# A change to a kernel

A Trainium2 kernel in raw Bass. Each change is traced through the code before it is run; then its result is given, and at the end why.

## The inputs

From the reference program:

~~~python
kernel_name = 'mk_gnn_preln_d1_gnn_r32_d9c630'
~~~

The reference program's inputs, by name, type and shape:

~~~text
x: float32 [500, 256]
src: int32 [16500]
dst: int32 [16500]
edge_attr_128: float32 [16500, 128]
edge_weight: float32 [16500]
L0_gnn_w1: float32 [256, 64]
L0_gnn_b1: float32 [64]
L0_gnn_kw1: float32 [128, 32]
L0_gnn_kb1: float32 [32]
L0_gnn_kw2: float32 [32, 4160]
L0_gnn_kb2: float32 [4160]
L0_gnn_w2: float32 [64, 256]
L0_gnn_b2: float32 [256]
L0_gnn_g_in: float32 [256]
L0_gnn_be_in: float32 [256]
L0_gnn_m_in: float32 [256]
L0_gnn_v_in: float32 [256]
L0_gnn_g_msg: float32 [64]
L0_gnn_be_msg: float32 [64]
L0_gnn_m_msg: float32 [64]
L0_gnn_v_msg: float32 [64]
L0_gnn_g_upd: float32 [64]
L0_gnn_be_upd: float32 [64]
L0_gnn_m_upd: float32 [64]
L0_gnn_v_upd: float32 [64]
L0_gnn_g_out: float32 [256]
L0_gnn_be_out: float32 [256]
L0_gnn_m_out: float32 [256]
L0_gnn_v_out: float32 [256]
~~~

## The kernel

This version passes the check below. Parts that the changes do not touch are left out, as marked.

~~~python
import concourse.bass as bass
from concourse import mybir
from contextlib import ExitStack
N, D, E, H, KH, DE = 500, 256, 16500, 64, 32, 128
P = 128
TILES = -(-E // P)
QT = 4
HT = QT // 2
GQ = 4
GT = QT * GQ
GROUPS = TILES // GT
assert TILES == GROUPS * GT + 1
FQUADS = GROUPS * GQ
QUADS = FQUADS + 1
PAIRS = 2 * FQUADS + 1
HALVES = 4
# ... lines 17 to 29 stand in the diff
    fp32, bf16, fp16, i32, u32 = (mybir.dt.float32, mybir.dt.bfloat16, mybir.dt.float16, mybir.dt.int32,
                                  mybir.dt.uint32)
    ALU = mybir.AluOpType
    ACT = mybir.ActivationFunctionType
    AX = mybir.AxisListType
    ds = bass.ds
    table = nc.dram_tensor("m_table", (2 * N, P), fp32).ap()
    with ExitStack() as ctx:
        def sb(name, shape, dt=fp32):
            return ctx.enter_context(nc.sbuf_tensor(name, shape, dt))
        def pb(name, shape, dt=fp32):
            return ctx.enter_context(nc.psum_tensor(name, shape, dt))
        def sem(name):
            return ctx.enter_context(nc.semaphore(name))
        xs = sb("xs", [NP, 2, 2, D])
        srcb = sb("srcb", [P, FQUADS * HT * P], fp16)
        srce = sb("srce", [P, TILES], i32)
        dste = sb("dste", [P, TILES], i32)
        tile_i = sb("tile_i", [P, TILES], i32)
        we = sb("we", [P, TILES])
        ea = sb("ea", [P, LEAD + 1, GT * P])
        ea_last = sb("ea_last", [P, P])
        w1s = sb("w1s", [P, 2, H])
        kw1s = sb("kw1s", [P, KH])
        kbd = sb("kbd", [P, CA, P])
        w2s = sb("w2s", [P, D])
# ... lines 56 to 62 stand in the diff
        sd = sb("sd", [P, 4])
        rs = sb("rs", [P, 4])
        nt = sb("nt", [P, 4])
        scl = sb("scl", [P, 4])
        bia = sb("bia", [P, 4])
        varo = sb("varo", [P, D])
        sdo = sb("sdo", [P, D])
        rso = sb("rso", [P, D])
        nto = sb("nto", [P, D])
        w2e = sb("w2e", [P, D])
        xb = sb("xb", [NP, 2, 2, D])
        st = sb("st", [NP, NC, 6])
        mv = sb("mv", [NP, NC, 2])
        lv = sb("lv", [NP, NC])
        lsd = sb("lsd", [NP, NC])
        lrs = sb("lrs", [NP, NC])
        lnt = sb("lnt", [NP, NC])
        lnb = sb("lnb", [NP, NC])
        h = sb("h", [NP, NC, D])
        lit = sb("lit", [P, 2, N])
        mt = sb("mt", [H, N])
        m3 = sb("m3", [NP, NC, 3, H], bf16)
        mrem = sb("mrem", [NP, NC, H])
        mrem2 = sb("mrem2", [NP, NC, H])
        mtab = sb("mtab", [NP, NC, 2, P])
        nid = sb("nid", [P, NC])
        par_i = sb("par_i", [P, TILES], i32)
        tpar_i = sb("tpar_i", [P, TILES], i32)
        par = sb("par", [P, TILES, 2])
        src2 = sb("src2", [P, TILES], i32)
        base = sb("base", [P, TILES])
        half_f = sb("half_f", [1, TILES + 3])
        half_i = sb("half_i", [1, TILES + 3], i32)
        rel = sb("rel", [P, TILES])
        off = sb("off", [P, TILES])
        off2 = sb("off2", [P, TILES])
# ... lines 99 to 129 stand in the diff
        h_ready = sem("h_ready")
        hT_ready = sem("hT_ready")
        li_ready = sem("li_ready")
        z_ready = sem("z_ready")
        mt_ready = sem("mt_ready")
        mT_ready = sem("mT_ready")
        m3_ready = sem("m3_ready")
        mtab_ready = sem("mtab_ready")
        table_sent = sem("table_sent")
        consts_ready = sem("consts_ready")
        bad_ready = sem("bad_ready")
        badsum_ready = sem("badsum_ready")
# ... lines 142 to 147 stand in the diff
        onehot_ready = sem("onehot_ready")
        front_done = sem("front_done")
        sm_ready = sem("sm_ready")
        rhs_ready = sem("rhs_ready")
        back_done = sem("back_done")
        prod_ready = sem("prod_ready")
        added = sem("added")
        sweep_done = sem("sweep_done")
        u_done = sem("u_done")
        updt_ready = sem("updt_ready")
        rows_ready = sem("rows_ready")
        w2e_ready = sem("w2e_ready")
        out_mm = sem("out_mm")
# ... lines 161 to 166 stand in the diff
            missed = eng.value_load(flag[0:1, 0:1], min_val=0, max_val=P)
            with eng.If(missed > 0):
                with eng.Fori(1, SWEEPS + 1) as s:
                    eng.wait_ge(sweep_done, s)
                    sweep(s)
                eng.wait_ge(sweep_done, SWEEPS + 1)
            eng.end_ifs()
# ... lines 174 to 200 stand in the diff
                sp.wait_ge(out_ready, 2 * c + 2)
                sp.dma_start(rows_of[:, c], outs[:, c]).then_inc(out_sent, 16)
# ... lines 203 to 232 stand in the diff
                            out=sg[:, slot, t, :], out_offset=None, in_=table,
                            in_offset=bass.IndirectOffsetOnAxis(ap=gfix[:, slot, t:t + 1].bitcast(u32), axis=0)
                        ).then_inc(gathered[slot], 16)
# ... lines 236 to 254 stand in the diff
                    gather(q)
                group(0, first=True)
                with pool.Fori(1, GROUPS - 1) as g:
                    group(g)
                group(GROUPS - 1, last=True)
# ... lines 260 to 272 stand in the diff
            act.wait_ge(scales_ready, 1)
            for c in range(NC):
                nc.scalar.activation(h[:, c, :], xs[:, c // 2, c % 2, :], ACT.Relu, scale=lrs[:, c:c + 1],
                                     bias=lnb[:, c:c + 1]).then_inc(h_ready, 1)
            act.wait_ge(scales_ready, 2)
            act.wait_ge(hT_ready, 1)
            for a in range(2):
                nc.scalar.activation(lit[:, a, :], pf[:, a, 0:N], ACT.Relu, scale=scl[:, a:a + 1],
                                     bias=bia[:, a:a + 1]).then_inc(li_ready, 1)
            act.wait_ge(z_ready, 1)
            nc.scalar.activation(mt[:], pa[0:H, 0, 0:N], ACT.Relu, scale=scl[0:H, 2:3],
                                 bias=bia[0:H, 2:3]).then_inc(mt_ready, 1)
# ... lines 285 to 294 stand in the diff
                        act.wait_ge(back_done, p0 + 2 * (qi - 1))
                    for t in range(HT):
                        for b in range(2):
                            ins = nc.scalar.activation(sm[:, pq, t, b, :], pf[:, pq, t * H:(t + 1) * H], ACT.Copy,
                                                       scale=par[:, ds(tile + t, 1), b])
                    ins.then_inc(sm_ready, 1)
                def take_products(qi, q, h, tiles=HT, first=False):
                    act.wait_ge(back_done, p0 + 2 * qi + (h + 1))
# ... lines 303 to 321 stand in the diff
            sweeps(act, sweep)
            act.wait_ge(u_done, 1)
            nc.scalar.activation(updt[:], pr[:, 0, 0:N // 2], ACT.Relu, scale=scl[:, 3:4],
                                 bias=bia[:, 3:4]).then_inc(updt_ready, 1)
        @block.vector
        def _(dve):
            done = [0]
            def step(ins):
                done[0] += 1
                ins.then_inc(dv, 1)
                dve.wait_ge(dv, done[0])
            def inverse_root(r, s, v, t):
                step(nc.vector.reciprocal(r, s))
                step(nc.vector.tensor_tensor(t, r, r, ALU.mult))
# ... lines 336 to 341 stand in the diff
            step(ins)
            for c in range(NC):
                ins = nc.vector.bn_aggr(mv[:, c, :], st[:, c, :])
            step(ins)
            step(nc.vector.tensor_scalar_add(lv[:], mv[:, :, 1], LN_EPS))
            dve.wait_ge(ld["cols"], 16)
            nc.vector.tensor_scalar_add(var[:], colp[:, 12:16], BN_EPS).then_inc(stats_ready, 1)
            dve.wait_ge(roots_ready, 1)
            dve.wait_ge(stats_ready, 1)
            inverse_root(lrs[:], lsd[:], lv[:], lnt[:])
            step(nc.vector.tensor_tensor(lnb[:], mv[:, :, 0], lrs[:], ALU.mult))
            nc.vector.tensor_scalar_mul(lnb[:], lnb[:], -1.0).then_inc(scales_ready, 1)
            inverse_root(rs[:], sd[:], var[:], nt[:])
            step(nc.vector.tensor_tensor(scl[:], colp[:, 0:4], rs[:], ALU.mult))
            step(nc.vector.tensor_copy(nt[:], colp[:, 8:12]))
            step(nc.vector.tensor_tensor(nt[:, 2:3], colp[:, 10:11], colp[:, 16:17], ALU.subtract))
            step(nc.vector.tensor_tensor(nt[:], nt[:], scl[:], ALU.mult))
            nc.vector.tensor_tensor(bia[:], colp[:, 4:8], nt[:], ALU.subtract).then_inc(scales_ready, 1)
# ... lines 360 to 370 stand in the diff
            step(nc.vector.tensor_copy(par[:, :, 1], par_i[:]))
            nc.vector.tensor_scalar(par[:, :, 0], par[:, :, 1], -1.0, 1.0, ALU.mult, ALU.add)
            nc.vector.tensor_scalar_mul(src2[:], srce[:], 2.0)
            step(nc.vector.tensor_single_scalar(tpar_i[:], tile_i[:], 1, op=ALU.bitwise_and))
            step(nc.vector.tensor_tensor(base[:], tile_i[:], tpar_i[:], ALU.subtract))
            step(nc.vector.tensor_scalar_mul(half_f[:, 0:TILES], base[0:1, :], 0.5))
            step(nc.vector.tensor_copy(half_i[:], half_f[:]))
            step(nc.vector.tensor_tensor(rel[:], dste[:], base[:], ALU.subtract))
            def slot_weights():
                for a in range(HALVES):
                    for b in range(2):
                        ins = nc.vector.scalar_tensor_tensor(out=wsel[:, :, b, a], in0=rel[:],
                                                             scalar=float(2 * a + b), in1=we[:],
                                                             op0=ALU.is_equal, op1=ALU.mult)
                return ins
            def half_weights():
                return nc.vector.tensor_tensor(wa[:], wsel[:, :, 0, :], wsel[:, :, 1, :], ALU.add)
            step(slot_weights())
            half_weights().then_inc(index_ready, 1)
            step(nc.vector.tensor_scalar_add(off[:], rel[:], -MID))
# ... lines 391 to 406 stand in the diff
            nc.vector.tensor_copy(mtab[:, :, 1, H:P], mp).then_inc(mtab_ready, 1)
            step(nc.vector.tensor_copy(m3[:, :, 0, :], mp))
            step(nc.vector.tensor_tensor(mrem[:], mp, m3[:, :, 0, :], ALU.subtract))
            step(nc.vector.tensor_copy(m3[:, :, 1, :], mrem[:]))
# ... lines 411 to 421 stand in the diff
            dve.wait_ge(cleared, 1)
            def sweep(s):
                f0, q0, p0, a0 = s * FQUADS, s * QUADS, s * PAIRS, s * TILES
                first_sweep = isinstance(s, int)
                def one_hot(qi, slot, chunks=range(NC), first=False):
                    if chunks[0] == 0 and not first:
                        dve.wait_ge(front_done, f0 + (qi - 3))
                    for c in chunks:
                        ins = nc.vector.tensor_scalar(oh[:, slot, c, :], srcb[0:NP, ds(qi * (HT * P), HT * P)],
                                                      nid[0:NP, c:c + 1], None, ALU.is_equal)
                    if chunks[-1] == NC - 1:
                        ins.then_inc(onehot_ready, 1)
                def outer(t0, qi, q, h, tiles=HT, first=False):
                    if h == 0:
                        dve.wait_ge(r_ready, q0 + (qi + 1))
                    if not first:
# ... lines 438 to 444 stand in the diff
                    dve.reg_load(regs[0:tiles], half_i[0:1, ds(t0, tiles)])
                    return [dve.snap(r, min_val=0, max_val=AW - HALVES) for r in regs[0:tiles]]
                def add(place, qi, q, t, first=False):
                    if t % HT == 0:
# ... lines 449 to 456 stand in the diff
                    for q in range(GQ):
                        qi, t0 = g * GQ + q, g * GT + q * QT
                        outers = 2 if not last or q < GQ - 2 else 1 if q == GQ - 2 else 0
                        one_hots = not last or q == 0
                        places = load_places(t0)
                        for t in range(QT):
                            add(places[t], qi, q, t, first and q == 0)
                            if t % HT == 0 and t // HT < outers:
                                outer(t0 + 2 * QT, qi + 2, q + 2, t // HT, HT if outers == 2 else 1)
# ... lines 466 to 472 stand in the diff
                    one_hot(q, q, first=True)
                for q in range(2):
                    for h in range(2):
# ... lines 476 to 482 stand in the diff
                    with dve.Fori(GROUPS - LEAD, GROUPS - 1) as g:
                        group(g)
                else:
                    with dve.Fori(1, GROUPS - 1) as g:
                        group(g)
                group(GROUPS - 1, last=True)
                add(load_places(TILES - 1, 1)[0], FQUADS, GQ, 0)
                dve.wait_ge(added, a0 + TILES)
            sweep(0)
            dve.sem_inc(sweep_done, 1)
            dve.wait_ge(flag_ready, 1)
            missed = dve.value_load(flag[0:1, 0:1], min_val=0, max_val=P)
            with dve.If(missed > 0):
                nc.vector.memset(am[:], 0.0)
                nc.vector.memset(base[:], float(-WIN))
                nc.vector.memset(half_f[:], float(-HALVES)).then_inc(win_step, 1)
                with dve.Fori(1, SWEEPS + 1) as s:
                    dve.wait_ge(sweep_done, s)
                    dve.wait_ge(win_step, s * 4 - 3)
                    nc.vector.tensor_scalar_add(half_f[:], half_f[:], float(HALVES))
                    nc.vector.tensor_scalar_add(base[:], base[:], float(WIN)).then_inc(win_step, 1)
# ... lines 504 to 512 left out
                    dve.sem_inc(sweep_done, 1)
            dve.end_ifs()
            dve.wait_ge(roots_ready, 2)
            inverse_root(rso[:], sdo[:], varo[:], nto[:])
            step(nc.vector.tensor_tensor(rso[:], rso[:], rowp[:, 0, :], ALU.mult))
            dve.wait_ge(ld["w2"], 32)
            nc.vector.tensor_tensor(w2e[:], w2s[:], rso[:], ALU.mult).then_inc(w2e_ready, 1)
            step(nc.vector.tensor_tensor(nto[:], rowp[:, 4, :], rowp[:, 2, :], ALU.subtract))
            step(nc.vector.tensor_tensor(nto[:], nto[:], rso[:], ALU.mult))
            step(nc.vector.tensor_tensor(nto[:], nto[:], rowp[:, 1, :], ALU.add))
            for c in range(NC):
                ins = nc.vector.tensor_tensor(xb[:, c // 2, c % 2, :], xs[:, c // 2, c % 2, :], nto[0:NP, :], ALU.add)
            step(ins)
            for c in range(NC):
                dve.wait_ge(out_mm, c + 1)
                nc.vector.tensor_tensor(outs[:, c // 2, c % 2, :], xb[:, c // 2, c % 2, :],
# ... lines 529 to 545 stand in the diff
                for a in range(2):
# ... lines 547 to 560 stand in the diff
                                          ident[0:H, 0:H])
            ins.then_inc(mT_ready, 1)
# ... lines 563 to 572 stand in the diff
                f0, q0, p0 = s * FQUADS, s * QUADS, s * PAIRS
                first_sweep = isinstance(s, int)
                def front(qi, slot, first=False):
                    pe.wait_ge(onehot_ready, f0 + (qi + 1))
                    if not first:
                        pe.wait_ge(sm_ready, f0 + (qi - 1))
                    pq = slot % 2
                    for t in range(HT):
                        for c in range(NC):
                            for part in range(3):
                                ins = nc.tensor.matmul(pf[:, pq, t * H:(t + 1) * H],
                                                       oh[:, slot, c, t * P:(t + 1) * P], m3[:, c, part, :],
                                                       start=c == 0 and part == 0, stop=c == NC - 1 and part == 2)
# ... lines 586 to 611 stand in the diff
                        if not (last and q == GQ - 1):
# ... lines 613 to 619 stand in the diff
                if first_sweep:
                    with pe.Fori(1, GROUPS - LEAD) as g:
                        group(g, edge=True)
                    with pe.Fori(GROUPS - LEAD, GROUPS - 1) as g:
                        group(g)
                else:
                    with pe.Fori(1, GROUPS - 1) as g:
                        group(g)
                group(GROUPS - 1, last=True)
# ... lines 629 to 638 stand in the diff
            pe.wait_ge(w2e_ready, 1)
            for c in range(2):
                for b in range(2):
                    nc.tensor.matmul(pa[0:NP, 2 * c + b, 0:D], updt[b * H:(b + 1) * H, c * NP:(c + 1) * NP],
                                     w2e[b * H:(b + 1) * H, :], start=True, stop=True).then_inc(out_mm, 1)
def kernel(x, src, dst, edge_attr_128, edge_weight, **params):
    import numpy as np
    import concourse.bacc as bacc
    from concourse import mybir as mb
    from concourse.bass_utils import run_bass_kernel_spmd
    p = {k[len("L0_gnn_"):]: np.asarray(v) for k, v in params.items()}
    src, dst, w = np.asarray(src), np.asarray(dst), np.asarray(edge_weight)
    pad = TILES * P - E
    src = np.concatenate([src, np.zeros(pad, src.dtype)])
    dst = np.concatenate([dst, np.repeat(dst[-1:], pad)])
    w = np.concatenate([w, np.zeros(pad, w.dtype)])
    kern = np.concatenate([p["kw2"], p["kb2"][None]]).reshape(C1, H + 1, H)
    wide = lambda v: np.concatenate([v, np.zeros(P - H, v.dtype)])
    twice = lambda v: np.concatenate([v, v])
    cols = [c for k in ("g", "be", "m", "v") for c in
            (p[k + "_in"][:P], p[k + "_in"][P:], wide(p[k + "_msg"]), twice(p[k + "_upd"]))] + [wide(p["b1"])]
    rows = [p[k + "_out"] for k in ("g", "be", "m", "v")] + [p["b2"], p["kb1"]]
    arrays = {
        "x": np.asarray(x),
        "src_row": src[:FQUADS * QT * P].reshape(FQUADS, 2, HT * P)[:, 1].reshape(1, -1),
        "src_col": src.reshape(TILES, P).T,
        "dst": dst.reshape(TILES, P).T,
        "tile_dst": dst[None, ::P],
        "w": w.reshape(TILES, P).T,
        "ea_t": np.concatenate([np.asarray(edge_attr_128), np.zeros((pad, DE), np.float32)]).T,
        "w1": p["w1"], "kw1": p["kw1"],
        "kmat": kern[:, 1:, :].transpose(2, 0, 1), "kmat0": kern[:, 0, :], "w2": p["w2"],
        "cols": np.stack(cols, axis=1), "rows": np.concatenate(rows)[None, :],
        "const": np.concatenate([np.eye(P), np.arange(P)[:, None]], axis=1).astype(np.float32),
# ... lines 673 to 676 left out
    args.append(nc.dram_tensor("out_x", (N, D), mb.dt.float32, kind="ExternalOutput").ap())
# ... lines 678 to 680 left out
~~~

## The check

Each version is built for the chip and then run in the instruction-level simulator with its race detector on. The run must end, and the outputs must be finite and agree with the reference within bounds. A version can fail by a data race, a semaphore race, a deadlock, NaN or inf, wrong values, a read of memory that it has not written, or a refusal by the build. The simulator fills memory that was never written with NaN and refuses most reads of bytes that still belong to an earlier tile.

## Change 1, to the kernel above

~~~diff
--- before.py
+++ after.py
@@ -17,13 +17,17 @@
 WIN = 2 * HALVES
 C1 = KH + 1
 RW = HALVES * C1
-TW = RW + 2 * HALVES
-CA = C1 + 2
+TW = RW + WIN
+ODD_B, MAIN, EVEN_B = 0, 2, C1 + 2
+CA = EVEN_B + 2
 AW = N // 2 + HALVES - 1
 NC, NP = 4, N // 4
 SWEEPS = -(-N // WIN)
-EARLY = 2
-LEAD = 3
+LEAD = 4
+BEFORE = LEAD + 1
+EDGE_STEPS = BEFORE + FQUADS - LEAD * GQ
+SRC_PARTS = (3 * GQ, 10, 10)
+assert sum(SRC_PARTS) == FQUADS
 BN_EPS = LN_EPS = 1e-5
 MID = (WIN - 1) / 2
 def gnn_kernel(nc, x, src_row, src_col, dst, tile_dst, w, ea_t, w1, kw1, kmat, kmat0, w2, cols, rows, const, out):
@@ -56,7 +60,6 @@
         colp = sb("colp", [P, 17])
         rowp = sb("rowp", [P, 5, D])
         kb1b = sb("kb1b", [P, KH])
-        kb1n = sb("kb1n", [P, KH])
         cst = sb("cst", [P, P + 1])
         ident, pcol = cst[:, 0:P], cst[:, P:P + 1]
         var = sb("var", [P, 4])
@@ -99,31 +102,34 @@
         worst = sb("worst", [P, 1])
         bad = sb("bad", [P, 1])
         ones = sb("ones", [P, 1])
+        root_of_one = sb("root_of_one", [P, 1])
         flag = sb("flag", [1, 1], i32)
         wsel = sb("wsel", [P, TILES, 2, HALVES])
         wa = sb("wa", [P, TILES, HALVES])
-        rsb = sb("rsb", [P, TILES, KH])
-        rq = sb("rq", [P, GQ, QT, C1])
+        rsb = sb("rsb", [P, TILES, C1])
+        rq = sb("rq", [P, GQ, QT, H])
         oh = sb("oh", [NP, GQ, NC, HT * P], bf16)
         sg = sb("sg", [P, GQ, HT, P])
         sm = sb("sm", [P, 2, HT, 2, H])
         gfix = sb("gfix", [P, GQ, HT], i32)
         rhs = sb("rhs", [P, 2, QT, C1, HALVES])
-        prod = sb("prod", [P, GQ, HT, TW])
+        prod = sb("prod", [P, GQ, HT * TW])
         am = sb("am", [P, CA, AW])
         updt = sb("updt", [P, N // 2])
-        outs = sb("outs", [NP, 2, 2, D])
+        outs = h[:].rearrange("p (c b) d -> p c b d", b=2)
         pf = pb("pf", [P, 2, 512])
         pr = pb("pr", [P, 2, 512])
         pa = pb("pa", [P, 4, 512])
-        ld = {k: sem("ld_" + k) for k in ("x", "src0", "src1", "srce", "dst", "tile", "w", "w1", "kw1", "k", "w2",
+        ld = {k: sem("ld_" + k) for k in ("x", "src0", "src1", "src2", "srce", "dst", "tile", "w", "w1", "kw1", "k", "w2",
                                           "cols", "rows", "kb1", "cst", "ea_last")}
-        ea_pre = [sem(f"ea_pre{i}") for i in range(LEAD)]
+        ea_first = [sem(f"ea_first{i}") for i in range(GQ)]
+        ea_pre = [sem(f"ea_pre{i}") for i in range(1, LEAD)]
         ea_in = [sem(f"ea_in{i}") for i in range(GQ)]
         gathered = [sem(f"gathered{i}") for i in range(GQ)]
         dv = sem("dv")
         win_step = sem("win_step")
         cleared = sem("cleared")
+        ones_ready = sem("ones_ready")
         stats_ready = sem("stats_ready")
         roots_ready = sem("roots_ready")
         scales_ready = sem("scales_ready")
@@ -142,6 +148,7 @@
         flag_ready = sem("flag_ready")
         index_ready = sem("index_ready")
         index_fixed = sem("index_fixed")
+        last_gather = sem("last_gather")
         edge_done = sem("edge_done")
         edge_taken = sem("edge_taken")
         r_ready = sem("r_ready")
@@ -161,6 +168,10 @@
         out_ready = sem("out_ready")
         out_sent = sem("out_sent")
         block = ctx.enter_context(nc.Block())
+        def steps_taken(qi, edge):
+            if not edge:
+                return EDGE_STEPS
+            return max(BEFORE + qi - 2, BEFORE) if isinstance(qi, int) else qi + (BEFORE - 2)
         def sweeps(eng, sweep):
             sweep(0)
             eng.wait_ge(flag_ready, 1)
@@ -174,27 +185,32 @@
         @block.sync
         def _(sp):
             sp.dma_start(xs[:], x.rearrange("(c p b) d -> p c b d", p=NP, b=2)).then_inc(ld["x"], 16)
+            sp.dma_start(kw1s[:], kw1).then_inc(ld["kw1"], 16)
             sp.dma_start(colp[:], cols).then_inc(ld["cols"], 16)
-            sp.dma_start(cst[:], const).then_inc(ld["cst"], 16)
-            sp.dma_start(kw1s[:], kw1).then_inc(ld["kw1"], 16)
+            for q in range(GQ):
+                sp.dma_start(ea[:, 0, q * QT * P:(q + 1) * QT * P],
+                             ea_t[:, q * QT * P:(q + 1) * QT * P]).then_inc(ea_first[q], 16)
             sp.dma_start(w1s[:], w1.rearrange("(a p) k -> p a k", p=P)).then_inc(ld["w1"], 16)
-            for g in range(LEAD):
-                sp.dma_start(ea[:, g, :], ea_t[:, g * GT * P:(g + 1) * GT * P]).then_inc(ea_pre[g], 16)
             sp.dma_start(ea_last[:], ea_t[:, (TILES - 1) * P:]).then_inc(ld["ea_last"], 16)
+            for g in range(1, LEAD):
+                sp.dma_start(ea[:, g, :], ea_t[:, g * GT * P:(g + 1) * GT * P]).then_inc(ea_pre[g - 1], 16)
             def load_quad(g, q):
                 col = g * (GT * P) + q * (QT * P)
                 sp.dma_start(ea[:, LEAD, q * QT * P:(q + 1) * QT * P],
                              ea_t[:, ds(col, QT * P)]).then_inc(ea_in[q], 16)
+            sp.wait_ge(table_sent, 16)
             for q in range(GQ):
                 load_quad(LEAD, q)
             sp.wait_ge(cleared, 2)
             for b in range(2):
-                sp.dma_start(kbd[b * H:(b + 1) * H, 0:C1, b * H:(b + 1) * H], kmat).then_inc(ld["k"], 16)
-                sp.dma_start(kbd[0:C1, C1 + b, b * H:(b + 1) * H], kmat0).then_inc(ld["k"], 16)
+                to = slice(b * H, (b + 1) * H)
+                sp.dma_start(kbd[to, MAIN:MAIN + C1, to], kmat).then_inc(ld["k"], 16)
+                sp.dma_start(kbd[0:C1, EVEN_B + b, to], kmat0).then_inc(ld["k"], 16)
+                sp.dma_start(kbd[H:H + C1, ODD_B + b, to], kmat0).then_inc(ld["k"], 16)
                 sp.dma_start(w2s[b * H:(b + 1) * H, :], w2).then_inc(ld["w2"], 16)
             with sp.Fori(LEAD, GROUPS - 1) as g:
                 for q in range(GQ):
-                    sp.wait_ge(edge_done, g * GQ + (q + 2))
+                    sp.wait_ge(edge_done, g * GQ + (q + (BEFORE - LEAD * GQ + 1)))
                     load_quad(g + 1, q)
             rows_of = out.rearrange("(c p b) d -> p c b d", p=NP, b=2)
             for c in range(2):
@@ -203,30 +219,24 @@
             sp.wait_ge(out_sent, 32)
         @block.gpsimd
         def _(pool):
-            half = LEAD * GQ * HT * P
-            pool.dma_start(srcb[:, 0:half], src_row[:, 0:half].to_broadcast([P, half])).then_inc(ld["src0"], 16)
-            pool.dma_start(srcb[:, half:],
-                           src_row[:, half:].to_broadcast([P, FQUADS * HT * P - half])).then_inc(ld["src1"], 16)
+            def load_src(part):
+                cols = slice(sum(SRC_PARTS[:part]) * HT * P, sum(SRC_PARTS[:part + 1]) * HT * P)
+                pool.dma_start(srcb[:, cols], src_row[:, cols].to_broadcast([P, SRC_PARTS[part] * HT * P])
+                               ).then_inc(ld[f"src{part}"], 16)
+            load_src(0)
             nc.gpsimd.memset(am[:], 0.0).then_inc(cleared, 1)
             nc.gpsimd.memset(kbd[:], 0.0).then_inc(cleared, 1)
             pool.wait_ge(consts_ready, 1)
             def sweep(s):
                 q0, p0 = s * QUADS, s * PAIRS
                 first_sweep = isinstance(s, int)
-                def fix_indices(t0, qi, slot, tiles=HT, first=False):
-                    if not first:
-                        pool.wait_ge(back_done, p0 + 2 * (qi - 3) - 1)
+                def fix_indices(t0, slot, tiles=HT):
                     nc.gpsimd.tensor_tensor(gfix[:, slot, 0:tiles], src2[:, ds(t0, tiles)], par_i[:, ds(t0, tiles)],
                                             ALU.add).then_inc(index_fixed, 1)
-                def make_r(t0, qi, slot, fixed, tiles=QT, first=False):
-                    if first_sweep:
-                        pool.wait_ge(edge_taken, QUADS if tiles == 1 else qi + 2)
+                def wait_to_gather(qi, first=False):
+                    pool.wait_ge(index_fixed, q0 + (qi + 1))
                     if not first:
-                        pool.wait_ge(back_done, p0 + 2 * (qi - 3))
-                    pool.wait_ge(index_fixed, q0 + fixed)
-                    nc.gpsimd.tensor_tensor(rq[:, slot, 0:tiles, 0:KH], rsb[:, ds(t0, tiles), :],
-                                            kb1b[:].unsqueeze(1).to_broadcast([P, tiles, KH]),
-                                            ALU.add).then_inc(r_ready, 1)
+                        pool.wait_ge(back_done, p0 + 2 * (qi - 4) + 1)
                 def gather(slot, tiles=HT):
                     for t in range(tiles):
                         pool.indirect_dma_start(
@@ -236,19 +246,20 @@
                 def group(g, first=False, last=False):
                     for q in range(GQ):
                         qi, t0 = g * GQ + q, g * GT + q * QT
-                        slot, tiles = (q + 3) % GQ, HT
-                        if last and q > 0:
-                            tiles = 1 if q == 1 else 0
-                        if tiles:
-                            fix_indices(t0 + 3 * QT, qi + 3, slot, tiles, first and q == 0)
-                        if not (last and q == GQ - 1):
-                            make_r(t0 + 2 * QT, qi + 2, (q + 2) % GQ, qi + 4 if tiles else QUADS,
-                                   1 if last and q == GQ - 2 else QT, first and q < 2)
-                        gather(slot, tiles)
-                for q in range(GQ - 1):
-                    fix_indices(q * QT, q, q, first=True)
-                for q in range(2):
-                    make_r(q * QT, q, q, GQ - 1, first=True)
+                        if last and q > 1:
+                            continue
+                        wait_to_gather(qi + 3, first and q == 0)
+                        if last and q == 1:
+                            pool.sem_inc(last_gather, 1)
+                        else:
+                            pool.wait_ge(gathered[q], s * (GROUPS * 16 * HT + 16 * (q == 0)) + (g + 1) * (16 * HT))
+                            fix_indices(t0 + GQ * QT, q, 1 if last else HT)
+                        gather((q + 3) % GQ, 1 if last and q == 1 else HT)
+                        if first and first_sweep and q < 2:
+                            load_src(q + 1)
+                for q in range(GQ):
+                    fix_indices(q * QT, q)
+                wait_to_gather(GQ - 1, first=True)
                 if first_sweep:
                     pool.wait_ge(table_sent, 16)
                 for q in range(GQ - 1):
@@ -260,13 +271,14 @@
             sweeps(pool, sweep)
         @block.scalar
         def _(act):
+            act.dma_start(cst[:], const).then_inc(ld["cst"], 16)
             act.dma_start(srce[:], src_col).then_inc(ld["srce"], 16)
             act.dma_start(dste[:], dst).then_inc(ld["dst"], 16)
             act.dma_start(tile_i[:], tile_dst.to_broadcast([P, TILES])).then_inc(ld["tile"], 16)
             act.dma_start(we[:], w).then_inc(ld["w"], 16)
             act.dma_start(kb1b[:], rows[:, 5 * D:].to_broadcast([P, KH])).then_inc(ld["kb1"], 16)
-            act.dma_start(rowp[:].rearrange("p a d -> p (a d)"),
-                          rows[:, 0:5 * D].to_broadcast([P, 5 * D])).then_inc(ld["rows"], 16)
+            act.wait_ge(ones_ready, 1)
+            nc.scalar.activation(root_of_one[:], ones[:], ACT.Sqrt)
             act.wait_ge(stats_ready, 1)
             nc.scalar.activation(lsd[:], lv[:], ACT.Sqrt)
             nc.scalar.activation(sd[:], var[:], ACT.Sqrt).then_inc(roots_ready, 1)
@@ -285,10 +297,19 @@
             act.wait_ge(mtab_ready, 1)
             act.dma_start(table.rearrange("(c p b2 b) k -> p c (b2 b k)", c=2, b2=2, b=2),
                           mtab[:].rearrange("p (c b2) b k -> p c (b2 b k)", c=2)).then_inc(table_sent, 16)
+            act.dma_start(rowp[:].rearrange("p a d -> p (a d)"),
+                          rows[:, 0:5 * D].to_broadcast([P, 5 * D])).then_inc(ld["rows"], 16)
             act.wait_ge(rows_ready, 1)
             nc.scalar.activation(sdo[:], varo[:], ACT.Sqrt).then_inc(roots_ready, 1)
             def sweep(s):
                 f0, p0, t0 = s * FQUADS, s * PAIRS, s * TILES
+                first_sweep = isinstance(s, int)
+                def take_r(tile, qi, slot, steps, tiles=QT, first=False):
+                    act.wait_ge(edge_taken, steps)
+                    if not first:
+                        act.wait_ge(back_done, p0 + 2 * (qi - 3))
+                    nc.scalar.activation(rq[:, slot, 0:tiles, 0:C1], rsb[:, ds(tile, tiles), :],
+                                         ACT.Relu).then_inc(r_ready, 1)
                 def place_messages(qi, tile, pq, first=False):
                     act.wait_ge(front_done, f0 + (qi + 1))
                     if not first:
@@ -303,19 +324,29 @@
                     if not first:
                         act.wait_ge(added, t0 + QT * (qi - 1))
                     slot = 2 * (q % 2) + h
-                    nc.scalar.copy(prod[:, slot, 0:tiles, :].rearrange("p t n -> p (t n)"),
-                                   pa[:, slot, 0:tiles * TW]).then_inc(prod_ready, 1)
-                def group(g, first=False, last=False):
+                    nc.scalar.copy(prod[:, slot, 0:tiles * TW], pa[:, slot, 0:tiles * TW]).then_inc(prod_ready, 1)
+                def group(g, first=False, last=False, edge=False):
                     for q in range(GQ):
                         qi, tile = g * GQ + q, g * GT + q * QT
                         if not (last and q == GQ - 1):
                             place_messages(qi + 1, tile + QT + HT, (q + 1) % 2, first and q == 0)
+                        if not (last and q == GQ - 1):
+                            take_r(tile + 2 * QT, qi + 2, (q + 2) % GQ, steps_taken(qi, edge),
+                                   1 if last and q == GQ - 2 else QT, first and q < 2)
                         for h in range(2):
                             take_products(qi, q, h, first=first and q < 2)
+                for q in range(2):
+                    take_r(q * QT, q, q, BEFORE, first=True)
                 place_messages(0, HT, 0, first=True)
-                group(0, first=True)
-                with act.Fori(1, GROUPS - 1) as g:
-                    group(g)
+                group(0, first=True, edge=first_sweep)
+                if first_sweep:
+                    with act.Fori(1, GROUPS - LEAD) as g:
+                        group(g, edge=True)
+                    with act.Fori(GROUPS - LEAD, GROUPS - 1) as g:
+                        group(g)
+                else:
+                    with act.Fori(1, GROUPS - 1) as g:
+                        group(g)
                 group(GROUPS - 1, last=True)
                 take_products(FQUADS, GQ, 0, 1)
             act.wait_ge(index_ready, 1)
@@ -336,6 +367,7 @@
                 step(nc.vector.tensor_tensor(t, t, v, ALU.mult))
                 step(nc.vector.tensor_scalar(t, t, -0.5, 1.5, ALU.mult, ALU.add))
                 step(nc.vector.tensor_tensor(r, r, t, ALU.mult))
+            nc.vector.memset(ones[:], 1.0).then_inc(ones_ready, 1)
             dve.wait_ge(ld["x"], 16)
             for c in range(NC):
                 ins = nc.vector.bn_stats(st[:, c, :], xs[:, c // 2, c % 2, :])
@@ -360,11 +392,10 @@
             dve.wait_ge(ld["cst"], 16)
             for c in range(NC):
                 nc.vector.tensor_scalar(nid[:, c:c + 1], pcol, 2.0, float(2 * NP * (c // 2) + c % 2), ALU.mult, ALU.add)
-            nc.vector.memset(ones[:], 1.0)
             nc.vector.memset(mtab[:], 0.0)
             nc.vector.memset(half_f[:], 0.0)
-            nc.vector.memset(pa[:, 2:4, 0:HT * TW], 0.0)
-            step(nc.vector.memset(rq[:, :, :, KH:C1], 1.0))
+            nc.vector.memset(rsb[:, :, KH:C1], 1.0)
+            step(nc.vector.memset(rq[:], 0.0))
             for k in ("srce", "dst", "tile", "w"):
                 dve.wait_ge(ld[k], 16)
             step(nc.vector.tensor_single_scalar(par_i[:], dste[:], 1, op=ALU.bitwise_and))
@@ -391,16 +422,14 @@
             step(nc.vector.tensor_tensor(off2[:], off[:], off[:], ALU.mult))
             step(nc.vector.reduce_max(worst[:], off2[:], AX.X))
             nc.vector.tensor_scalar(bad[:], worst[:], MID * MID + 0.5, None, ALU.is_gt).then_inc(bad_ready, 1)
+            dve.sem_inc(consts_ready, 1)
+            def take_edge_layer(t0, number, bank, tiles=QT):
+                dve.wait_ge(edge_done, number + 1)
+                nc.vector.tensor_tensor(
+                    rsb[:, ds(t0, tiles), 0:KH], pr[:, bank, 0:tiles * KH].rearrange("p (t c) -> p t c", c=KH),
+                    kb1b[:].unsqueeze(1).to_broadcast([P, tiles, KH]), ALU.add).then_inc(edge_taken, 1)
             dve.wait_ge(ld["kb1"], 16)
-            step(nc.vector.tensor_scalar_mul(kb1n[:], kb1b[:], -1.0))
-            dve.sem_inc(consts_ready, 1)
-            def take_edge_layer(t0, order, pq, tiles=QT):
-                dve.wait_ge(edge_done, order + 1)
-                nc.vector.tensor_tensor(
-                    rsb[:, ds(t0, tiles), :], pr[:, pq, 0:tiles * KH].rearrange("p (t c) -> p t c", c=KH),
-                    kb1n[:].unsqueeze(1).to_broadcast([P, tiles, KH]), ALU.max).then_inc(edge_taken, 1)
-            for i in range(EARLY):
-                take_edge_layer(i * QT, i, i % 2)
+            take_edge_layer(0, 0, 0, GT)
             dve.wait_ge(mT_ready, 1)
             mp = pa[0:NP, 1, 0:NC * H].rearrange("p (c k) -> p c k", k=H)
             nc.vector.tensor_copy(mtab[:, :, 0, 0:H], mp)
@@ -411,11 +440,10 @@
             step(nc.vector.tensor_tensor(mrem2[:], mrem[:], m3[:, :, 1, :], ALU.subtract))
             nc.vector.tensor_copy(m3[:, :, 2, :], mrem2[:]).then_inc(m3_ready, 1)
             dve.wait_ge(badsum_ready, 1)
-            step(nc.vector.tensor_copy(flag[:], pa[0:1, 0, 0:1]))
-            nc.vector.memset(pa[:, 0:2, 0:HT * TW], 0.0).then_inc(flag_ready, 1)
-            for i in range(EARLY, LEAD * GQ):
-                take_edge_layer(i * QT, i, i % 2)
-            take_edge_layer((TILES - 1), LEAD * GQ, (LEAD * GQ) % 2, 1)
+            nc.vector.tensor_copy(flag[:], pa[0:1, 0, 0:1]).then_inc(flag_ready, 1)
+            for g in range(1, LEAD):
+                take_edge_layer(g * GT, g, g % 2, GT)
+            take_edge_layer(TILES - 1, LEAD, LEAD % 2, 1)
             dve.wait_ge(ld["rows"], 16)
             nc.vector.tensor_scalar_add(varo[:], rowp[:, 3, :], BN_EPS).then_inc(rows_ready, 1)
             regs = [dve.alloc_register(f"half{t}") for t in range(QT)]
@@ -438,7 +466,7 @@
                         dve.wait_ge(back_done, p0 + 2 * (qi - 2) + (h + 1))
                     at = slice(h * HT, h * HT + tiles)
                     nc.vector.tensor_tensor(
-                        rhs[:, q % 2, at], rq[:, q % GQ, at].unsqueeze(3).to_broadcast([P, tiles, C1, HALVES]),
+                        rhs[:, q % 2, at], rq[:, q % GQ, at, 0:C1].unsqueeze(3).to_broadcast([P, tiles, C1, HALVES]),
                         wa[:, ds(t0 + h * HT, tiles), :].unsqueeze(2).to_broadcast([P, tiles, C1, HALVES]),
                         ALU.mult).then_inc(rhs_ready, 1)
                 def load_places(t0, tiles=QT):
@@ -449,8 +477,9 @@
                         dve.wait_ge(prod_ready, p0 + 2 * qi + (t // HT + 1))
                     if not (first and t == 0 and first_sweep):
                         dve.wait_ge(added, a0 + QT * qi + t)
-                    win = am[:, :, ds(place, HALVES)]
-                    got = prod[:, 2 * (q % 2) + t // HT, t % HT, :]
+                    blocks = slice(ODD_B, EVEN_B) if t % 2 else slice(MAIN, CA)
+                    win = am[:, blocks, ds(place, HALVES)]
+                    got = prod[:, 2 * (q % 2) + t // HT, t % HT * TW:(t % HT + 1) * TW]
                     nc.vector.tensor_tensor(win, win, got.rearrange("p (c a) -> p c a", a=HALVES),
                                             ALU.add).then_inc(added, 1)
                 def group(g, first=False, last=False, edge=False):
@@ -466,7 +495,7 @@
                             if t % HT == 1 and one_hots:
                                 one_hot(qi + 3, (q + 3) % GQ, range(t - 1, t + 1), first and q == 0)
                         if edge:
-                            take_edge_layer(t0 + LEAD * GT, qi + (LEAD * GQ + 1), (q + 1) % 2)
+                            take_edge_layer(t0 + LEAD * GT, qi + BEFORE, (q + BEFORE) % 2)
                 if first_sweep:
                     dve.wait_ge(ld["src0"], 16)
                 for q in range(GQ - 1):
@@ -476,7 +505,8 @@
                         outer(q * QT, q, q, h, first=True)
                 group(0, first=True, edge=first_sweep)
                 if first_sweep:
-                    dve.wait_ge(ld["src1"], 16)
+                    for part in (1, 2):
+                        dve.wait_ge(ld[f"src{part}"], 16)
                 if first_sweep:
                     with dve.Fori(1, GROUPS - LEAD) as g:
                         group(g, edge=True)
@@ -529,17 +559,19 @@
                                         pa[0:NP, c, 0:D], ALU.add).then_inc(out_ready, 1)
         @block.tensor
         def _(pe):
-            def edge_layer(order, ea_quad, pq, tiles=QT, first=False):
-                if not first:
-                    pe.wait_ge(edge_taken, order - 1)
+            def edge_layer(number, ea_tiles, bank, first_tile=0, tiles=QT):
+                if not isinstance(number, int) or number >= 2:
+                    pe.wait_ge(edge_taken, number - 1)
                 for t in range(tiles):
-                    ins = nc.tensor.matmul(pr[:, pq, t * KH:(t + 1) * KH], ea_quad[:, t * P:(t + 1) * P], kw1s[:],
-                                           start=True, stop=True)
-                ins.then_inc(edge_done, 1)
-            def early_edge_layer(i):
-                if i % GQ == 0:
-                    pe.wait_ge(ea_pre[i // GQ], 16)
-                edge_layer(i, ea[:, i // GQ, (i % GQ) * QT * P:(i % GQ + 1) * QT * P], i % 2, first=i < 2)
+                    ins = nc.tensor.matmul(pr[:, bank, (first_tile + t) * KH:(first_tile + t + 1) * KH],
+                                           ea_tiles[:, t * P:(t + 1) * P], kw1s[:], start=True, stop=True)
+                return ins
+            def first_quad(q):
+                pe.wait_ge(ea_first[q], 16)
+                return edge_layer(0, ea[:, 0, q * QT * P:(q + 1) * QT * P], 0, q * QT)
+            pe.wait_ge(ld["kw1"], 16)
+            first_quad(0)
+            first_quad(1)
             pe.wait_ge(ld["cst"], 16)
             for c in range(NC):
                 pe.wait_ge(h_ready, c + 1)
@@ -547,14 +579,13 @@
                     ins = nc.tensor.transpose(pf[:, a, c * NP:(c + 1) * NP], h[:, c, a * P:(a + 1) * P],
                                               ident[0:NP, 0:NP])
             ins.then_inc(hT_ready, 1)
+            first_quad(2)
             pe.wait_ge(ld["w1"], 16)
             for a in range(2):
                 pe.wait_ge(li_ready, a + 1)
                 ins = nc.tensor.matmul(pa[0:H, 0, 0:N], w1s[:, a, :], lit[:, a, :], start=a == 0, stop=a == 1)
             ins.then_inc(z_ready, 1)
-            pe.wait_ge(ld["kw1"], 16)
-            for i in range(EARLY):
-                early_edge_layer(i)
+            first_quad(3).then_inc(edge_done, 1)
             pe.wait_ge(mt_ready, 1)
             for c in range(NC):
                 ins = nc.tensor.transpose(pa[0:NP, 1, c * H:(c + 1) * H], mt[:, c * NP:(c + 1) * NP],
@@ -563,10 +594,11 @@
             pe.wait_ge(consts_ready, 1)
             pe.wait_ge(bad_ready, 1)
             nc.tensor.matmul(pa[0:1, 0, 0:1], bad[:], ones[:], start=True, stop=True).then_inc(badsum_ready, 1)
-            for i in range(EARLY, LEAD * GQ):
-                early_edge_layer(i)
+            for g in range(1, LEAD):
+                pe.wait_ge(ea_pre[g - 1], 16)
+                edge_layer(g, ea[:, g, :], g % 2, tiles=GT).then_inc(edge_done, 1)
             pe.wait_ge(ld["ea_last"], 16)
-            edge_layer(LEAD * GQ, ea_last, (LEAD * GQ) % 2, 1)
+            edge_layer(LEAD, ea_last, LEAD % 2, tiles=1).then_inc(edge_done, 1)
             pe.wait_ge(m3_ready, 1)
             pe.wait_ge(flag_ready, 1)
             def sweep(s):
@@ -586,26 +618,29 @@
                     ins.then_inc(front_done, 1)
                 def back(g, qi, q, tiles=QT, first=False):
                     pq, slot = q % 2, q % GQ
-                    for t in range(tiles):
-                        h = t // HT
-                        if t == 0:
+                    for h in range(-(-tiles // HT)):
+                        n = min(tiles, HT)
+                        if h == 0:
                             visits = (g + 1) * (16 * HT) if tiles == QT else GROUPS * 16 * HT + 16
                             pe.wait_ge(gathered[slot], s * (GROUPS * 16 * HT + 16 * (slot == 0)) + visits)
-                        if t == HT:
+                            pe.wait_ge(r_ready, q0 + (qi + 1))
+                        else:
                             pe.wait_ge(sm_ready, f0 + (qi + 1))
-                        if t % HT == 0:
-                            pe.wait_ge(rhs_ready, p0 + 2 * qi + (h + 1))
-                        if t % HT == 0 and not first:
+                        pe.wait_ge(rhs_ready, p0 + 2 * qi + (h + 1))
+                        if not first:
                             pe.wait_ge(prod_ready, p0 + 2 * qi + (h - 3))
-                        bank = pa[:, 2 * pq + h, (t % HT) * TW:(t % HT + 1) * TW]
-                        messages = sg[:, slot, t, :] if h == 0 else sm[:, pq, t - HT].rearrange("p b k -> p (b k)")
-                        nc.tensor.matmul(bank[:, 0:RW], messages, rhs[:, pq, t].rearrange("p c a -> p (c a)"),
-                                         start=True, stop=True)
-                        ins = nc.tensor.matmul(bank[0:C1, RW:TW], rq[:, slot, t, :],
-                                               wsel[:, ds(g * GT + (q * QT + t), 1), :, :]
-                                               .rearrange("p t b a -> p (t b a)"), start=True, stop=True)
-                        if t % HT == HT - 1 or t == tiles - 1:
-                            ins.then_inc(back_done, 1)
+                        bank = pa[:, 2 * pq + h, :]
+                        for i in range(n):
+                            messages = sg[:, slot, i, :] if h == 0 else sm[:, pq, i].rearrange("p b k -> p (b k)")
+                            at = i * (RW + 2 * WIN)
+                            nc.tensor.matmul(bank[:, at:at + RW], messages,
+                                             rhs[:, pq, h * HT + i].rearrange("p c a -> p (c a)"),
+                                             start=True, stop=True)
+                        nc.tensor.matmul(bank[:, RW:RW + n * WIN],
+                                         rq[:, slot, h * HT:(h + 1) * HT, :].rearrange("p t c -> p (t c)"),
+                                         wsel[:, ds(g * GT + (q * QT + h * HT), n), :, :]
+                                         .rearrange("p t b a -> p (t b a)"),
+                                         start=True, stop=True).then_inc(back_done, 1)
                 def group(g, first=False, last=False, edge=False):
                     for q in range(GQ):
                         qi = g * GQ + q
@@ -613,7 +648,8 @@
                             front(qi + 1, (q + 1) % GQ, first=first and q == 0)
                         if edge:
                             pe.wait_ge(ea_in[q], (g + 1) * 16)
-                            edge_layer(qi + (LEAD * GQ + 1), ea[:, LEAD, q * QT * P:(q + 1) * QT * P], (q + 1) % 2)
+                            edge_layer(qi + BEFORE, ea[:, LEAD, q * QT * P:(q + 1) * QT * P],
+                                       (q + BEFORE) % 2).then_inc(edge_done, 1)
                         back(g, qi, q, first=first and q < 2)
                 front(0, 0, first=True)
                 group(0, first=True, edge=first_sweep)
@@ -629,10 +665,10 @@
                 back(GROUPS - 1, FQUADS, GQ, 1)
             sweeps(pe, sweep)
             pe.wait_ge(sweep_done, 1)
-            pe.wait_ge(ld["k"], 64)
+            pe.wait_ge(ld["k"], 96)
             for c in range(CA):
-                rows_in = P if c < C1 else C1
-                ins = nc.tensor.matmul(pr[:, 0, 0:N // 2], kbd[0:rows_in, c, :], am[0:rows_in, c, 0:N // 2],
+                rows = slice(H, H + C1) if c < MAIN else slice(0, P if c < EVEN_B else C1)
+                ins = nc.tensor.matmul(pr[:, 0, 0:N // 2], kbd[rows, c, :], am[rows, c, 0:N // 2],
                                        start=c == 0, stop=c == CA - 1)
             ins.then_inc(u_done, 1)
             pe.wait_ge(updt_ready, 1)
~~~

### Trace

1. The hunks, in order.
 - Constants: LEAD 3 to 4, BEFORE=5, EDGE_STEPS=5+32-16=21, blocks ODD_B 0, MAIN 2, EVEN_B 35, CA 37.
 - Buffers: kb1n gone, root_of_one added, rsb widened to C1, rq to H, prod flattened, `outs` becomes a view of `h`; ea, kbd and am grow through the constants.
 - Semaphores: ea_first, ea_pre, src2, ones_ready, last_gather.
 - SP: load order, a wait on table_sent, an ODD_B load, a new edge_done offset.
 - Pool: make_r gone, gfix reuse paced by `gathered`, srcb in three parts.
 - ACT: cst and rowp loads moved, an early Sqrt, take_r.
 - DVE: memsets, edge layers of 16 tiles, the add order, flag without clearing pa.
 - PE: the first layer interleaved, back() with one wide rq matmul per half, the final row slices.

2. Space. ea gains 8192 bytes, so the total is close to the limit and is added in bytes per partition.
 - xs 4096, srcb 16384, four 516-byte tables 2064, ea 40960: 63504.
 - ea_last, w1s, kw1s 1152; kbd 37*512=18944; w2s 1024; colp 68; rowp 5120; kb1b 128; cst 516: 90456.
 - Six small tensors 96; varo to w2e 5120; xb 4096; st to lnb 208; h 4096; lit 4000; mt 2000: 110072.
 - m3, mrem, mrem2 3584; mtab 4096; nid 16; par_i, tpar_i, par 2064; src2, base 1032; half_f, half_i 1056; rel, off, off2 1548: 123468.
 - worst to flag 20; wsel 4128; wa 2064; rsb 129*33*4=17028; rq 4096; oh 8192; sg 4096; sm and gfix 2080; rhs 4224; prod 4480: 173876.
 - am 37*253*4=37444, updt 1000: 212320.
 The Trainium skill's SBUF page gives 224 KiB less 16 KiB of descriptor scratch, about 208 KiB, which is 212992. That leaves a few hundred bytes. Rounding each tensor to 32 bytes would give about 213184, slightly over; the Trainium skill does not say how raw tensors are rounded. Without the `outs` view the sum would be over in either case. This stays an open risk.

3. Edge layer numbering. Layers 0 to 3 are groups, 4 is tile 128, and 5 to 20 are quads 16 to 31 (qi 0 to 15). A group layer fills 16*32=512 fp32, exactly one pr bank. PE waits `edge_taken, number - 1` from number 2: layer 2 needs layer 0 taken, layer 4 needs layers 0 to 2. Bank parity `(q + BEFORE) % 2` agrees on PE and DVE. The four pieces of layer 0 end in one increment at `first_quad(3).then_inc(edge_done, 1)`, and matmuls complete in program order.

4. ea slot 4. SP at g=4 waits edge_done >= 16+q-10 = q+6, which means layer 5+q is done, the reader of that quarter. At g=6 it waits q+14, layer 13+q, the reader of group 6. PE's ea_in waits are 16, 32, 48, 64. They match. Could SP's wait on table_sent starve anything? x, kw1, ea_first, w1, ea_last and ea_pre are issued before it, while cst and kb1 come from ACT; the path to mtab_ready needs nothing later on SP.

5. take_r. It reads rsb after `act.wait_ge(edge_taken, steps)`: 5 for quads 0 and 1, covering tiles 0 to 63 and 128. At qi=14 the wait is 17; quad 16 is layer 5, needing only 6. At qi=16 it is 21, met at the end of DVE's qi=15, which needs ACT's products for quad 15, issued earlier on ACT. No cycle. Reuse of the rq slot waits back_done 2*(m-3), both halves of quad m-4. r_ready reaches 33 with the one-tile call at last q=2. The values are max(x+b, 0) with the 1.0 column kept by Relu, and DVE sets that column before any edge_taken.

6. Gathers. Four fixes come first; at iteration qi the wait is index_fixed >= qi+4, and 4+qi have been issued before it. sg slot (q+3)%4 waits back_done >= 2*(qi-1)+1, the half of quad qi-1 that reads sg. gfix slot q is rewritten only after `gathered[q]` >= (g+1)*32, the completed gather of quad qi. In the last group q=0 gathers quad 31 and fixes tile 128; q=1 waits index_fixed 33 (4+29) and gathers one tile. last_gather has no printed waiter and blocks nothing.

7. Product layout. RW=132, WIN=8, TW=140. Tile 0 main is 0:132, the wide matmul fills 132:148, tile 1 main is 148:280. Prod 0:140 is main then bias, so `slice(MAIN, CA)` is 35 blocks of 4. Prod 140:280 is bias then main, so `slice(ODD_B, EVEN_B)` is also 35. The rq stationary is 128 columns: tile 0 lands on rows 0:64, tile 1 on rows 64:128. Even bias is useful in rows 0:33, odd in 64:97; the cross rows hold finite sums and are not read at the end. With n=1 the second rq tile is old or zero, its rows unused. All 128 rows of each copied column are written, so the removed pa memsets leave no unwritten read.

8. The last contraction. `slice(H, H + C1)` starts both operands at partition 64 with K=33, a legal row position, into all 128 output rows with start at c=0. The Trainium skill's PSUM page warns about different row tiles in one bank: the row-64 pieces (c=0,1) and row-0 pieces (c=35,36) have 33 full-height matmuls between them. The kbd loads number 3*2, so 96 is right, and they wait `cleared, 2`.

9. Flag and pa. Could PE overwrite pa bank 0 or 1 while DVE reads? `flag_ready` rides on the flag copy itself and m3_ready follows the last read of mp; PE waits for both before its sweep. `pa` bank reuse still waits `prod_ready` 2*qi+h-3, the same slot two quads back.

10. The `outs` view. DVE writes h's bytes only after out_mm, long after PE's transposes, the only readers of h. SP stores after out_ready. The view keeps shape [125,2,2,256].

11. Remaining moves. ones is written first on DVE, and ACT waits ones_ready. consts_ready now precedes kb1b's wait, yet Pool no longer reads kb1b and src2 is followed by waited steps. srcb part 0 covers 12 quads; group 0 uses at most quad 6, and DVE waits for parts 1 and 2 after it, which Pool issues in its first two iterations without needing DVE beyond group 0. rowp's load waits only on mtab_ready, which DVE gives before waiting for rows. `rows` in PE and `cols` in load_src are local to their functions.

12. Weighing. No ordering or value fault was found. The tightest point is the SBUF sum: 212320 bytes of about 208 KiB, which fits as counted and would be a build refusal only if tensors are padded. The riskiest new access is ACT's read of rsb, closed by `act.wait_ge(edge_taken, steps)`. The forecast is a pass, with refusal by the build as the main alternative.

Verdict before the run: it passes the check (chance of passing: 74 in 100).

### Result

The version was refused by the build.

~~~text
AssertionError: ran out of SBUF while allocating tensor updt (dt.float32[128, 250]); need 1000B, have 700B (base=228644, top=229344)
  line 714, in kernel: gnn_kernel(nc, *args)
  line 118, in gnn_kernel: updt = sb("updt", [P, N // 2])
  line 43, in sb: return ctx.enter_context(nc.sbuf_tensor(name, shape, dt))
~~~

## Trying a fix

Step 2 named this refusal as its open risk. `ea` grew by 8192 bytes, and the allocator stands at 228644 under a top of 229344, so `updt` finds 700 of its 1000 bytes. The repair places `updt` in `lit`, which is dead after `z_ready`.

~~~diff
--- before.py
+++ after.py
@@ -116,5 +116,5 @@
         prod = sb("prod", [P, GQ, HT * TW])
         am = sb("am", [P, CA, AW])
-        updt = sb("updt", [P, N // 2])
+        updt = lit[:, 0, 0:N // 2]
         outs = h[:].rearrange("p (c b) d -> p c b d", b=2)
         pf = pb("pf", [P, 2, 512])
@@ -353,5 +353,5 @@
             sweeps(act, sweep)
             act.wait_ge(u_done, 1)
-            nc.scalar.activation(updt[:], pr[:, 0, 0:N // 2], ACT.Relu, scale=scl[:, 3:4],
+            nc.scalar.activation(updt, pr[:, 0, 0:N // 2], ACT.Relu, scale=scl[:, 3:4],
                                  bias=bia[:, 3:4]).then_inc(updt_ready, 1)
         @block.vector
~~~

Nothing is allocated in SBUF after `am`, since `outs` is a view, so 700 bytes stay free. The view has 128 partitions and 250 columns, as before. ACT writes it after `u_done`, long after the matmuls that read `lit` raised `z_ready`, and PE reads it after `updt_ready`. No semaphore count changes. The remaining risk is a fault in the new schedule or the partition-64 matmuls, which the refusal kept from running. Chance of passing: 81 in 100.

The patched version failed with a data race.

~~~text
PsumBankConflict: PSUM bank conflict (core 0): PE WRITE(pr) and the earlier PE WRITE(pr) both use PSUM bank 2, partitions 0-31, and nothing orders them: the earlier instruction is PE instruction #1108 and engine PE is only synchronized with PE instructions through #1106. PSUM collision: two Tensor Engine matmuls from different row tiles (stationary operands at SBUF partitions 64 and 0, tiling mode 64x128) write the same PSUM bank quadrant (partitions 0-127 and 0-127) without ordering. The PE array runs different row tiles of one tiling mode concurrently; on trn2 this is NRT error 1004 (PSUM_COLLISION) at 4 or more fp32 columns per matmul and silently wrong sums at 1-2 columns. Order the two with a semaphore wait, or put them on different banks. (neuron-cc's scheduler fences such pairs, in a pass concourse does not run; Tile serializes the accesses to each PSUM bank.)
[cut]
~~~

### A second try, on top of the first

The run shows that the first cause was right: the build succeeds, and a fault that the refusal hid now shows. The message, cut at the end, names two unordered PE writes to `pr`, bank 2, with operands at partitions 64 and 0 in mode 64x128; #1108 is the earlier write. In the last contraction, change 1 gives c=0,1 `slice(H, H + C1)`, 33 rows from 64, while c=35,36 use 33 rows from 0. All write `pr[:, 0, 0:N // 2]`. The 33 full-height matmuls between them, on which step 8 relied, supply no wait. A repair must order the row tiles, separate banks or use one tile shape. Full height does the last without a semaphore: `kbd` is zeroed outside its loads, and the other rows of `am` hold finite sums.

~~~diff
--- before.py
+++ after.py
@@ -668,6 +668,5 @@
             pe.wait_ge(ld["k"], 96)
             for c in range(CA):
-                rows = slice(H, H + C1) if c < MAIN else slice(0, P if c < EVEN_B else C1)
-                ins = nc.tensor.matmul(pr[:, 0, 0:N // 2], kbd[rows, c, :], am[rows, c, 0:N // 2],
+                ins = nc.tensor.matmul(pr[:, 0, 0:N // 2], kbd[:, c, :], am[:, c, 0:N // 2],
                                        start=c == 0, stop=c == CA - 1)
             ins.then_inc(u_done, 1)
~~~

All 37 matmuls now use 128 rows, so no two row tiles meet in this bank. The added rows of `kbd` are zeros from Pool's memset. The added rows of `am` start at zero and receive finite sums, since the wide `rq` matmul writes all 128 rows; their products are zero. The later `w2e` matmuls use rows 0 and 64 but put them in different banks. The counts 96 and 37 stand. A fault in the cut part, or wrong values, remains possible. Chance of passing: 87 in 100.

The patched version passed the check.

The run confirms that both patches together pass, though not on a chip. They cure both faults for the check and give up the 33-row contractions, unneeded for c=35,36. "A repair must order the row tiles, separate banks or use one tile shape" is too narrow: 33-row and 128-row operands may mix where all start at partition 0, as before change 1.

## Why change 1 failed

Two rules decide. The first is the space rule: each SBUF tensor takes its bytes on every partition and likely starts on a 32-byte boundary. The raw sizes through `am` are 211320 bytes, 17324 below `base`. The Trainium skill's SBUF page gives 16384 of that as descriptor scratch, and boundaries would add 812; the last 128 stay unexplained here. Before the change the raw sum was 9520 bytes lower: `ea`, `am`, `rq`, `kbd`, `rsb` and `root_of_one` add 13744, while the `outs` view and `kb1n` give back 4224.

The second is that queue order does not keep matmuls of different row tiles of one tiling mode apart in one PSUM bank quadrant. The Trainium skill's PSUM page leaves that synchronization to software. The old `rows_in = P if c < C1 else C1` started every operand of the last contraction at partition 0, so no second row tile reached the bank.

On a chip. The build refuses this version, so no program exists and nothing reaches a chip.

The trace in hindsight. Step 2 reached the right place and dropped it. Its padded figure, "about 213184, slightly over", is exactly what 32-byte rounding of every tensor gives. It then called this "an open risk", and step 12 wrote "which fits as counted", taking the unpadded sum as the likelier one without support. Rounding costs 864 bytes in all against a margin of a few hundred, and the SBUF page's "about 208 KiB" is an approximate figure. A total over the limit under one ordinary rounding should have lowered the chance well below 74.

Step 8 also found the right lines. It recalled the warning about different row tiles in one bank, then let 33 matmuls in between stand for an order. Distance in the queue is no wait: a semaphore wait or an explicit drain between the 33-row matmuls at partition 64 and those at partition 0, separate banks, or one start partition would have cured it. Step 12's "No ordering or value fault was found" was therefore wrong too.

To carry over. When a change enlarges SBUF tensors until the raw sum is within about 1 KiB of the limit, add the rounding of each tensor whose size is not a multiple of the boundary and treat the SBUF page's approximate usable size as approximate. If the padded sum exceeds it, expect an allocation refusal. When matmuls from different row tiles of one tiling mode write one PSUM bank in the same 32-partition quadrant, look for a semaphore wait or an explicit drain between them; other matmuls in between do not replace it.
